# A change to a kernel

A Trainium2 kernel in Tile for eight cores. Each change is traced through the code before it is run; then its result is given, and at the end why.

## The inputs

From the reference program:

~~~python
kernel_name = 'mk_decoder_postln_d1_seqx_r4_33bc7c'
~~~

The reference program's inputs, by name, type and shape, before any split over the cores:

~~~text
x: bfloat16 [16, 256, 256]
ctx_2048: bfloat16 [16, 77, 512]
L0_attn_Wqkv: bfloat16 [256, 768]
L0_attn_Wproj: bfloat16 [256, 256]
L0_attn_bproj: bfloat16 [256]
L0_xattn_w_qkv: bfloat16 [768, 256]
L0_xattn_w_proj: bfloat16 [256, 256]
L0_xattn_b_proj: bfloat16 [256]
L0_ffn_router_w: bfloat16 [8, 256]
L0_ffn_router_b: bfloat16 [8]
L0_ffn_gate_w: bfloat16 [8, 1024, 256]
L0_ffn_up_w: bfloat16 [8, 1024, 256]
L0_ffn_down_w: bfloat16 [8, 256, 1024]
~~~

## The kernel

This version passes the check below.

~~~python
import contextlib
import concourse.bass as bass
import concourse.tile as tile
from concourse import mybir
from concourse.libnrt import PhysicalAddress, get_dma_mask_from_physical, logical_to_physical_core_id
FP32 = mybir.dt.float32
BF16 = mybir.dt.bfloat16
U32 = mybir.dt.uint32
AF = mybir.ActivationFunctionType
ALU = mybir.AluOpType
AX = mybir.AxisListType
B = 2
N = 256
C = 256
H = 16
D = 16
NC = 77
T = 4
E = 8
F = 1024
CAP = 96
MAIN = 64
REM = 32
EPS = 1e-5
NEG = -1e30
GROUPS = [list(range(8))]
def input_shard_spec():
    all8 = ("core_a", "core_b", "hbm")
    return {
        "x": (all8, None, None),
        "ctx_2048": (all8, None, None),
        "L0_ffn_gate_w": (all8, None, None),
        "L0_ffn_up_w": (all8, None, None),
        "L0_ffn_down_w": (all8, None, None),
    }
def first_bits(mask, n):
    out = 0
    for _ in range(n):
        low = mask & -mask
        assert low, "too few engines"
        out |= low
        mask ^= low
    return out
def bc(ap, pos, n):
    v = ap.unsqueeze(pos)
    shape = list(v.shape)
    shape[pos] = n
    return v.to_broadcast(shape)
def kernel(tc, ins, outs):
    nc = tc.nc
    ins = {k: v[tuple(slice(None) for _ in v.shape)] for k, v in ins.items()}
    x, ctx = ins["x"], ins["ctx_2048"]
    out = outs[0][:, :, :]
    wqkv, wproj, bproj = ins["L0_attn_Wqkv"], ins["L0_attn_Wproj"], ins["L0_attn_bproj"]
    wqkv2, wproj2, bproj2 = ins["L0_xattn_w_qkv"], ins["L0_xattn_w_proj"], ins["L0_xattn_b_proj"]
    rw, rb = ins["L0_ffn_router_w"], ins["L0_ffn_router_b"]
    gw, uw, dw = ins["L0_ffn_gate_w"], ins["L0_ffn_up_w"], ins["L0_ffn_down_w"]
    with contextlib.ExitStack() as ctxs, tc.sbuf_pool(name="sb", bufs=1) as sb, tc.psum_pool(name="ps", bufs=1) as ps, \
         tc.manual_schedule(engines={mybir.EngineType.PE, mybir.EngineType.Activation}):
        def tl(name, shape, dt=BF16, tag=None, bufs=1):
            return sb.tile(shape, dt, name=name, tag=tag or name, bufs=bufs)
        def bank(tag, shape, dt=FP32):
            return ps.tile(shape, dt, name=tag, tag=tag, bufs={"sc": 2, "av": 2, "m": 2}[tag])
        queue = []
        now = [0]
        def later(n, fn):
            queue.append((now[0] + n, len(queue), fn))
        def tick():
            now[0] += 1
            while True:
                due = [q for q in queue if q[0] <= now[0]]
                if not due:
                    return
                q = min(due, key=lambda q: q[:2])
                queue.remove(q)
                q[2]()
        def flush():
            while queue:
                tick()
        x_sb = [tl(f"x_sb{b}", [128, 2, C]) for b in range(B)]
        w_qkv = tl("w_qkv", [128, 2, 768])
        nc.sync.dma_start(x_sb[0][:], x[0].rearrange("(u p) c -> p u c", p=128))
        nc.scalar.dma_start(w_qkv[:], wqkv.rearrange("(k p) c -> p k c", p=128))
        nc.sync.dma_start(x_sb[1][:], x[1].rearrange("(u p) c -> p u c", p=128))
        raw = tl("raw", [128, 6144])
        gw_n = raw[:, 0:2048].rearrange("p (k c) -> p k c", c=C)
        uw_n = raw[:, 2048:4096].rearrange("p (k c) -> p k c", c=C)
        dw_n = raw[:, 4096:6144].rearrange("p (k c) -> p k c", c=F)
        nc.sync.dma_start(gw_n, gw.rearrange("e (k p) c -> p (e k) c", p=128))
        nc.scalar.dma_start(uw_n, uw.rearrange("e (k p) c -> p (e k) c", p=128))
        nc.sync.dma_start(dw_n, dw.rearrange("e (k p) c -> p (e k) c", p=128))
        w_proj = tl("w_proj", [128, 2, C])
        nc.scalar.dma_start(w_proj[:], wproj.rearrange("(k p) c -> p k c", p=128))
        bp_bc = tl("bp_bc", [128, C])
        nc.sync.dma_start(bp_bc[:], bproj.partition_broadcast(128))
        w2_n = tl("w2_n", [128, 6, C])
        nc.sync.dma_start(w2_n[:], wqkv2.rearrange("(k p) c -> p k c", p=128))
        ctx_sb = tl("ctx_sb", [NC, B, 512])
        nc.sync.dma_start(ctx_sb[:], ctx.rearrange("b m c -> m b c"))
        wp2_n = tl("wp2_n", [128, 2, C])
        nc.sync.dma_start(wp2_n[:], wproj2.rearrange("(k p) c -> p k c", p=128))
        bp2_bc = tl("bp2_bc", [128, C])
        nc.sync.dma_start(bp2_bc[:], bproj2.partition_broadcast(128))
        rw_n = tl("rw_n", [E, C])
        nc.sync.dma_start(rw_n[:], rw)
        rb_n = tl("rb_n", [1, E])
        nc.sync.dma_start(rb_n[:], rb.unsqueeze(0))
        ones = tl("ones", [128, 128])
        nc.vector.memset(ones[:], 1.0)
        warm = bank("av", [128, 512])
        for _ in range(20):
            nc.tensor.matmul(warm[:, 0:128], ones[:], ones[:], start=True, stop=True)
        ident = tl("ident", [128, 128])
        nc.gpsimd.affine_select(out=ident[:], in_=ones[:], pattern=[[-1, 128]], compare_op=ALU.is_equal,
                                fill=0.0, base=0, channel_multiplier=1)
        hmask = tl("hmask", [128, 8, 64])
        nc.gpsimd.memset(hmask[:], 1.0)
        nc.gpsimd.affine_select(out=hmask[:], in_=hmask[:], pattern=[[-16, 8], [0, 64]], compare_op=ALU.is_ge,
                                fill=0.0, base=0, channel_multiplier=1)
        nc.gpsimd.affine_select(out=hmask[:], in_=hmask[:], pattern=[[16, 8], [0, 64]], compare_op=ALU.is_ge,
                                fill=0.0, base=15, channel_multiplier=-1)
        identf = tl("identf", [128, 128], FP32)
        nc.gpsimd.tensor_copy(identf[:], ident[:])
        neghalf = tl("neghalf", [128, 1], FP32)
        nc.gpsimd.memset(neghalf[:], -0.5)
        KS = [0, 56, 120, 176]
        band = tl("band", [80, 4, 64])
        nc.gpsimd.memset(band[:], 0.0)
        for j in range(4):
            off = KS[j] - 64 * j
            nc.gpsimd.affine_select(out=band[:, j, :], in_=band[:, j, :], pattern=[[1, 64]], compare_op=ALU.is_ge,
                                    fill=NEG, base=8 - off, channel_multiplier=-1)
            nc.gpsimd.affine_select(out=band[:, j, :], in_=band[:, j, :], pattern=[[-1, 64]], compare_op=ALU.is_ge,
                                    fill=NEG, base=8 + off, channel_multiplier=1)
        v1 = [tl(f"v1{b}", [80, 4, H, 17]) for b in range(B)]
        v2 = [tl(f"v2{b}", [128, 2, H, 17]) for b in range(B)]
        ve = tl("ve", [NC, B, H, 17])
        for t_ in (v1[0], v1[1], v2[0], v2[1], ve):
            nc.gpsimd.memset(t_[:].rearrange("p a h e -> p (a h) e")[:, :, 16:17], 1.0)
        upper = tl("upper", [128, 128])
        nc.gpsimd.affine_select(out=upper[:], in_=ones[:], pattern=[[1, 128]], compare_op=ALU.is_gt,
                                fill=0.0, base=0, channel_multiplier=-1)
        iota_e = tl("iota_e", [128, E], FP32)
        nc.gpsimd.iota(iota_e[:], pattern=[[1, E]], base=0, channel_multiplier=0, allow_small_or_imprecise_dtypes=True)
        iota_s = tl("iota_s", [128, CAP])
        nc.gpsimd.iota(iota_s[:], pattern=[[1, CAP]], base=1, channel_multiplier=0, allow_small_or_imprecise_dtypes=True)
        x1b = [tl(f"x1b{b}", [128, 2, C], FP32) for b in range(B)]
        x1h = [tl(f"x1h{b}", [128, 2, C]) for b in range(B)]
        x2h = [tl(f"x2h{b}", [128, 2, C], tag=f"x1h{b}") for b in range(B)]
        x2l = [tl(f"x2l{b}", [128, 2, C]) for b in range(B)]
        w_gu = tl("w_gu", [128, E, 4096])
        early = tl("early", [128, E * 2048], tag="w_dn")
        w_mine = tl("w_mine", [128, 6144])
        w2T = tl("w2T", [128, 2, 768])
        wp2T = tl("wp2T", [128, 2, C])
        rwT = tl("rwT", [128, 2, E], FP32)
        keT = tl("keT", [128, 2, B, NC])
        def ln_stats(src):
            st = tl("st", [128, 6], FP32, bufs=4)
            nc.vector.bn_stats(st[:], src)
            mv = tl("mv", [128, 2], FP32, bufs=4)
            nc.vector.bn_aggr(mv[:], st[:])
            rs = tl("rs", [128, 1], FP32, bufs=4)
            nc.vector.tensor_scalar_add(rs[:], mv[:, 1:2], EPS)
            nc.gpsimd.tensor_tensor(rs[:], rs[:], neghalf[:], op=ALU.pow)
            return mv[:, 0:1], rs[:]
        def normalise(eng, dst, src, mr):
            eng.tensor_scalar(dst, src, mr[0], mr[1], op0=ALU.subtract, op1=ALU.mult)
        def broadcast(dst, src):
            with tc.collective(replica_groups=GROUPS, shared_outs=[dst], sems=1) as cc:
                (recv,) = cc.sems
                inc = cc.remote_dma_broadcast_einops(dst, src, remote_sem=recv, repeat="R p f -> S p R f")
                cc.wait_inc(recv, inc, acquire=[dst])
        def to_rank0(cc, sem, dst, src):
            for arm in tc.SwitchCoreId([mybir.EngineType.Pool]):
                rank = arm.logical % 8
                root = logical_to_physical_core_id(arm.logical - rank, arm.node_id_4)
                pa = PhysicalAddress.from_phys(root, node_id=arm.node_id_4)
                mask = first_bits(get_dma_mask_from_physical(int(arm) % 128, root), 8)
                cc.remote_dma(dst[:, rank], src, remote_sem=sem, pid=pa.pnc, routing_id=pa.rid, dma_engine_mask=mask)
                if rank == 0:
                    cc.wait_inc(sem, 64, acquire=[dst])
        weight_tiles = {}
        def weights():
            for wi, wn in enumerate((gw_n, uw_n)):
                for k in range(2):
                    pt = bank("m", [128, 1024], BF16)
                    for f in range(8):
                        nc.tensor.transpose(pt[:, f * 128:(f + 1) * 128], wn[:, f, k * 128:(k + 1) * 128], ident[:])
                    dst = w_mine[:, wi * 2048 + k * 1024: wi * 2048 + (k + 1) * 1024]
                    (nc.scalar.copy if k else nc.vector.tensor_copy)(dst, pt[:])
                    yield
            broadcast(w_gu[:], w_mine[:, 0:4096])
            for g in range(2):
                pt = bank("m", [128, 1024], BF16)
                for f4 in range(4):
                    f = g * 4 + f4
                    for k in range(2):
                        nc.tensor.transpose(pt[:, f4 * 256 + k * 128: f4 * 256 + (k + 1) * 128],
                                            dw_n[:, k, f * 128:(f + 1) * 128], ident[:])
                dst = w_mine[:, 4096 + g * 1024: 4096 + (g + 1) * 1024]
                (nc.scalar.copy if g else nc.vector.tensor_copy)(dst, pt[:])
                yield
            w_dn = weight_tiles["dn"] = tl("w_dn", [128, E, 2048])
            broadcast(w_dn[:], w_mine[:, 4096:6144])
            yield
        def setup2():
            for b in range(B):
                nc.gpsimd.tensor_copy(ve[:, b, :, 0:16], ctx_sb[:, b, 256:512].rearrange("m (h d) -> m h d", d=16))
            for k in range(2):
                pt = bank("m", [128, 1024], BF16)
                for m in range(6):
                    nc.tensor.transpose(pt[:, m * 128:(m + 1) * 128], w2_n[:, m, k * 128:(k + 1) * 128], ident[:])
                (nc.scalar.copy if k else nc.vector.tensor_copy)(w2T[:, k, :], pt[:, 0:768])
                yield
            pt = bank("m", [128, 1024], BF16)
            for k in range(2):
                for m in range(2):
                    nc.tensor.transpose(pt[:, k * 256 + m * 128:k * 256 + (m + 1) * 128], wp2_n[:, m, k * 128:(k + 1) * 128], ident[:])
                nc.tensor.transpose(pt[:, 512 + k * 8:512 + k * 8 + 8], rw_n[:, k * 128:(k + 1) * 128], ident[0:E, 0:E])
            nc.vector.tensor_copy(wp2T[:].rearrange("p k c -> p (k c)"), pt[:, 0:512])
            nc.vector.tensor_copy(rwT[:].rearrange("p k c -> p (k c)"), pt[:, 512:528])
            yield
            pt = bank("m", [128, 1024], BF16)
            for a in range(2):
                for b in range(B):
                    o = (a * 2 + b) * 128
                    nc.tensor.transpose(pt[:, o:o + NC], ctx_sb[:, b, a * 128:(a + 1) * 128], ident[0:NC, 0:NC])
            ptv = pt[:, 0:512].rearrange("p (a b m) -> p a b m", a=2, b=2)[:, :, :, 0:NC]
            nc.vector.tensor_copy(keT[:], ptv)
            yield
        def to_T(src):
            xT = tl("xT", [128, 2, 256], bufs=2)
            pt = bank("m", [128, 2, 2, 128], BF16)
            for k in range(2):
                for u in range(2):
                    nc.tensor.transpose(pt[:, k, u, :], src[:, u, k * 128:(k + 1) * 128], ident[:])
            nc.vector.tensor_copy(xT[:], pt[:].rearrange("p k u t -> p k (u t)"))
            return xT
        def project_q(xT, w):
            q = tl("q", [128, 2, 256], bufs=2)
            pq = bank("m", [128, 2, 256])
            for a in range(2):
                for k in range(2):
                    nc.tensor.matmul(pq[:, a, :], w[:, k, a * 128:(a + 1) * 128], xT[:, k, :], start=k == 0, stop=k == 1)
            nc.scalar.copy(q[:], pq[:])
            return q
        def per_head(q, b, late=None):
            qm_t = tl("qm", [128, 4096]) if b == 0 else late if late is not None else tl("qm1", [128, 6144], tag="raw")
            qm = qm_t[:, 0:4096].rearrange("p (a h q) -> p a h q", a=2, h=8)
            for a in range(2):
                nc.vector.tensor_mul(qm[:, a].rearrange("p h (r q) -> p h r q", r=4),
                                     bc(q[:, a, :].rearrange("p (r q) -> p r q", r=4), 1, 8), bc(hmask[:], 2, 4))
            return qm
        def project_k(xT, w):
            kT = tl("kT", [128, 2, 256], bufs=2)
            pq = bank("m", [128, 2, 256])
            for a in range(2):
                for k in range(2):
                    nc.tensor.matmul(pq[:, a, :], w[:, k, 256 + a * 128:256 + (a + 1) * 128], xT[:, k, :], start=k == 0, stop=k == 1)
            nc.scalar.copy(kT[:], pq[:])
            return kT
        def attn_tail(av, w, resid, done):
            avv = av[:, 0:H * 17].rearrange("p (h e) -> p h e", e=17)
            rc = tl("rc", [128, H], FP32, bufs=4)
            nc.vector.reciprocal(rc[:], avv[:, :, 16])
            ao = tl("ao", [128, H, 16], bufs=2)
            nc.vector.tensor_mul(ao[:], avv[:, :, 0:16], bc(rc[:], 2, 16))
            def step2():
                pt = bank("m", [128, 2, 128], BF16)
                for k in range(2):
                    nc.tensor.transpose(pt[:, k, :], ao[:].rearrange("p h d -> p (h d)")[:, k * 128:(k + 1) * 128], ident[:])
                aoT = tl("aoT", [128, 2, 128], bufs=2)
                (nc.vector.tensor_copy if w is wp2T else nc.scalar.copy)(aoT[:], pt[:])
                def step3():
                    pp = bank("m", [128, C])
                    for k in range(2):
                        nc.tensor.matmul(pp[:], aoT[:, k, :], w[:, k, :], start=k == 0, stop=k == 1)
                    y = tl("y", [128, C], FP32, bufs=2)
                    nc.vector.tensor_add(y[:], pp[:], resid)
                    done(y, ln_stats(y[:]))
                later(1, step3)
            later(1, step2)
        def p1_proj(b, st):
            for u in range(2):
                nc.gpsimd.tensor_add(x1b[b][:, u, :], x_sb[b][:, u, :], bp_bc[:])
            xT = to_T(x_sb[b])
            yield
            q = project_q(xT, w_qkv)
            if b:
                st["q_all"] = q
            else:
                st["q"] = per_head(q, b)
            yield
            st["k"] = project_k(xT, w_qkv)
            yield
            for jp in range(2):
                pv = bank("m", [128, 2, 256])
                for j2 in range(2):
                    c0 = KS[jp * 2 + j2]
                    for k in range(2):
                        nc.tensor.matmul(pv[0:80, j2, :], xT[:, k, c0:c0 + 80], w_qkv[:, k, 512:768], start=k == 0, stop=k == 1)
                (nc.vector.tensor_copy if jp else nc.scalar.copy)(
                    v1[b][:, 2 * jp:2 * jp + 2, :, 0:16], pv[0:80].rearrange("p j (h d) -> p j h d", d=16))
                yield
        def p1_attn(b, st):
            qT, kT = st["q"], st["k"]
            for jp in range(2):
                cell = {}
                for blk in range(2):
                    sc = bank("sc", [128, 2, 8, 64])
                    for j2 in range(2):
                        j = jp * 2 + j2
                        nc.tensor.matmul(sc[0:80, j2], kT[:, blk, KS[j]:KS[j] + 80], qT[:, blk, :, 64 * j:64 * j + 64],
                                         start=True, stop=False)
                        nc.tensor.matmul(sc[0:80, j2], ident[0:80, 0:80], bc(band[:, j, :], 1, 8), start=False, stop=True)
                    pT = tl("pT", [128, 1024], bufs=3)
                    pv = pT[0:80].rearrange("p (j h q) -> p j h q", j=2, h=8)
                    nc.scalar.activation(pv, sc[0:80], AF.Exp, scale=0.25)
                    def do_av(blk=blk, pv=pv, jp=jp, cell=cell):
                        if blk == 0:
                            cell["av"] = bank("av", [128, 512])
                        av = cell["av"]
                        for h8 in range(8):
                            h = blk * 8 + h8
                            for j2 in range(2):
                                nc.tensor.matmul(av[64 * j2:64 * j2 + 64, h * 17:(h + 1) * 17], pv[:, j2, h8, :],
                                                 v1[b][:, jp * 2 + j2, h, :], start=True, stop=True, tile_position=(0, 64 * j2))
                        if blk == 1:
                            def done(y, mr, u=jp):
                                normalise(nc.vector, x1h[b][:, u, :], y[:], mr)
                                normalise(nc.vector, x1b[b][:, u, :], y[:], mr)
                                nc.gpsimd.tensor_add(x1b[b][:, u, :], x1b[b][:, u, :], bp2_bc[:])
                            attn_tail(av, w_proj, x1b[b][:, jp, :], done)
                    later(2, do_av)
                    tick()
                    yield
        def p2_proj(b, st):
            x1T = to_T(x1h[b])
            yield
            st["q"] = per_head(project_q(x1T, w2T), b)
            yield
            st["k"] = project_k(x1T, w2T)
            yield
            pv = bank("m", [128, 2, 256])
            for u in range(2):
                for k in range(2):
                    nc.tensor.matmul(pv[:, u, :], x1T[:, k, u * 128:(u + 1) * 128], w2T[:, k, 512:768], start=k == 0, stop=k == 1)
            nc.vector.tensor_copy(v2[b][:, :, :, 0:16], pv[:].rearrange("p u (h d) -> p u h d", d=16))
            yield
        def p2_attn(b, st):
            qT, kT = st["q"], st["k"]
            cell = {}
            first = [True, True]
            for kb in range(3):
                kp = NC if kb == 0 else 128
                for blk in range(2):
                    for hh in range(2):
                        sc = bank("sc", [128, 4, 256])
                        lhs = keT[:, blk, b, :] if kb == 0 else kT[:, blk, (kb - 1) * 128:kb * 128]
                        for h2 in range(2):
                            h0 = hh * 4 + h2 * 2
                            nc.tensor.matmul(sc[0:kp, 2 * h2:2 * h2 + 2, :], lhs, qT[:, blk, h0:h0 + 2, :], start=True, stop=True)
                        pT = tl("pT", [128, 1024], bufs=3)
                        nc.scalar.activation(pT[0:kp], sc[0:kp].rearrange("p h q -> p (h q)"), AF.Exp, scale=0.25)
                        def do_av(kb=kb, kp=kp, blk=blk, hh=hh, pT=pT):
                            if not cell:
                                cell["av"] = [bank("av", [128, 512]) for _ in range(2)]
                            for h4 in range(4):
                                h = blk * 8 + hh * 4 + h4
                                vv = ve[:, b, h, :] if kb == 0 else v2[b][:, kb - 1, h, :]
                                for u in range(2):
                                    o = h4 * 256 + u * 128
                                    nc.tensor.matmul(cell["av"][u][:, h * 17:(h + 1) * 17], pT[0:kp, o:o + 128], vv,
                                                     start=first[u], stop=kb == 2, skip_group_check=True)
                                    first[u] = False
                            if kb == 2 and blk == 1 and hh == 1:
                                for u in range(2):
                                    def done(y, mr, u=u):
                                        x2f = tl("x2f", [128, C], FP32, bufs=2)
                                        st["x2f", u] = x2f
                                        normalise(nc.vector, x2f[:], y[:], mr)
                                        nc.gpsimd.tensor_copy(x2h[b][:, u, :], x2f[:])
                                        nc.gpsimd.tensor_sub(x2l[b][:, u, :], x2f[:], x2h[b][:, u, :])
                                    attn_tail(cell["av"][u], wp2T, x1b[b][:, u, :], done)
                        later(2, do_av)
                        tick()
                        yield
        def route(b, st):
            pt = bank("m", [128, 2, 2, 128])
            for u in range(2):
                for k in range(2):
                    nc.tensor.transpose(pt[:, u, k, :], s2[b]["x2f", u][:, k * 128:(k + 1) * 128], identf[:])
            x2T = tl("x2T", [128, 2, 2, 128], FP32)
            (nc.scalar.copy if b else nc.vector.tensor_copy)(x2T[:], pt[:])
            yield
            lgp = bank("m", [128, 2, E])
            for u in range(2):
                nc.tensor.matmul(lgp[:, u, :], ones[0:1, :], rb_n[:], start=True, stop=False)
                for k in range(2):
                    nc.tensor.matmul(lgp[:, u, :], x2T[:, u, k, :], rwT[:, k, :], start=False, stop=k == 1)
            m8 = tl("m8", [128, 2, 8], FP32)
            i8 = tl("i8", [128, 2, 8], U32)
            for u in range(2):
                nc.vector.max(m8[:, u, :], lgp[:, u, :])
                nc.vector.max_index(i8[:, u, :], m8[:, u, :], lgp[:, u, :])
            oh = tl("oh", [128, 2, 2, E], FP32)
            nc.vector.tensor_tensor(oh[:], bc(bc(iota_e[:], 1, 2), 1, 2), bc(i8[:, :, 0:2], 3, E), op=ALU.is_equal)
            oh1, oh2 = oh[:, :, 0, :], oh[:, :, 1, :]
            A = tl("A", [128, 2, E])
            nc.vector.tensor_add(A[:], oh1, oh2)
            yield
            pos = bank("m", [128, 2, E])
            nc.tensor.matmul(pos[:], upper[:], A[:], start=True, stop=False, skip_group_check=True)
            nc.tensor.matmul(pos[:, 1, :], ones[:], A[:, 0, :], start=False, stop=True, skip_group_check=True)
            posm = tl("posm", [128, 2, E])
            nc.vector.scalar_tensor_tensor(posm[:], pos[:], 1.0, A[:], op0=ALU.add, op1=ALU.mult)
            P_t = tl("P_t", [128, 2, 768], tag="w_qkv")
            Pm = P_t[:, :, 0:512].rearrange("p u (e s) -> p u e s", e=E)
            Pr = P_t[:, :, 512:768].rearrange("p u (e s) -> p u e s", e=E)
            for u in range(2):
                nc.vector.tensor_tensor(Pm[:, u], bc(iota_s[:, 0:MAIN], 1, E), bc(posm[:, u, :], 2, MAIN), op=ALU.is_equal)
                nc.vector.tensor_tensor(Pr[:, u], bc(iota_s[:, MAIN:CAP], 1, E), bc(posm[:, u, :], 2, REM), op=ALU.is_equal)
            d = tl("d", [128, 2], FP32)
            nc.gpsimd.tensor_sub(d[:], m8[:, :, 0], m8[:, :, 1])
            th = tl("th", [128, 2], FP32)
            nc.scalar.activation(th[:], d[:], AF.Tanh, scale=0.5)
            gate = tl("gate", [128, 2, E], FP32)
            nc.gpsimd.tensor_sub(gate[:], oh1, oh2)
            nc.gpsimd.tensor_mul(gate[:], gate[:], bc(th[:], 2, E))
            nc.gpsimd.tensor_add(gate[:], gate[:], A[:])
            gateb = tl("gateb", [128, 2, E])
            nc.gpsimd.tensor_scalar_mul(gateb[:], gate[:], 0.5)
            G_t = tl("G_t", [128, 6, C], tag="w2_n")
            G_v = G_t[:].rearrange("p a c -> p (a c)").rearrange("p (u f) -> p u f", u=2)
            Gm = G_v[:, :, 0:512].rearrange("p u (e s) -> p u e s", e=E)
            Gr = G_v[:, :, 512:768].rearrange("p u (e s) -> p u e s", e=E)
            for u in range(2):
                nc.gpsimd.tensor_mul(Gm[:, u], Pm[:, u], bc(gateb[:, u, :], 2, MAIN))
                nc.gpsimd.tensor_mul(Gr[:, u], Pr[:, u], bc(gateb[:, u, :], 2, REM))
            st["G"] = Gm, Gr
            yield
            xg = tl("xg", [128, 2, E, CAP], bufs=2)
            st["xg"] = xg
            for P, n, s0 in ((Pm, MAIN, 0), (Pr, REM, MAIN)):
                for k in range(2):
                    px = bank("m", [128, E, n])
                    for u in range(2):
                        nc.tensor.matmul(px[:], x2h[b][:, u, k * 128:(k + 1) * 128], P[:, u].rearrange("p e s -> p (e s)"),
                                         start=u == 0, stop=u == 1)
                    (nc.vector.tensor_copy if k else nc.scalar.copy)(xg[:, k, :, s0:s0 + n], px[:])
                    yield
        def weights_T(b, st):
            Gm, Gr = st["G"]
            WT_t = tl("WT", [128, 2, 768], tag="WT" if b else "w2T")
            WT = WT_t[:].rearrange("p a c -> p (a c)").rearrange("p (a c) -> p a c", c=256)
            st["WT"] = WT
            for c in range(6):
                pt = bank("m", [128, 256], BF16)
                for u in range(2):
                    src = Gm[:, u, 2 * c:2 * c + 2, :] if c < 4 else Gr[:, u, 4 * (c - 4):4 * (c - 4) + 4, :]
                    nc.tensor.transpose(pt[:, u * 128:(u + 1) * 128], src.rearrange("p e s -> p (e s)"), ident[:])
                (nc.scalar.copy if b else nc.vector.tensor_copy)(WT[:, c, :], pt[:])
                yield
        def ffn(b, st):
            xg = st["xg"]
            cell = {}
            hts = {}
            def scatter(c, ysb, last):
                if not cell:
                    acc = cell["acc"] = bank("av", [128, 2, C])
                    for s, src in enumerate((x2h[b], x2l[b])):
                        nc.tensor.matmul(acc[:].rearrange("p u c -> p (u c)"), ident[:], src[:].rearrange("p u c -> p (u c)"),
                                         start=s == 0, stop=False, skip_group_check=True)
                for u in range(2):
                    nc.tensor.matmul(cell["acc"][:, u, :], st["WT"][:, c, u * 128:(u + 1) * 128], ysb[:],
                                     start=False, stop=last, skip_group_check=True)
            def down(c):
                es = [2 * c, 2 * c + 1] if c < 4 else range(4 * (c - 4), 4 * (c - 4) + 4)
                s0, n = (0, MAIN) if c < 4 else (MAIN, REM)
                yp = bank("m", [128, C])
                for f in range(8):
                    for q, e in enumerate(es):
                        nc.tensor.matmul(yp[n * q:n * q + n, :], hts[e][:, f, s0:s0 + n],
                                         weight_tiles["dn"][:, e, f * 256:(f + 1) * 256],
                                         start=f == 0, stop=f == 7, tile_position=(0, n * q), skip_group_check=True)
                ysb = tl("ysb", [128, C], bufs=2)
                nc.scalar.copy(ysb[:], yp[:])
                later(1, lambda: scatter(c, ysb, c == 5))
            for e in range(E):
                hT = tl("hT", [128, 8, CAP], bufs=6)
                hts[e] = hT
                for f2 in range(2):
                    gu = bank("sc", [128, 2, 512])
                    guv = gu[:, :, 0:4 * CAP].rearrange("p w (q s) -> p w q s", q=4)
                    for w in range(2):
                        for q in range(4):
                            f = f2 * 4 + q
                            for k in range(2):
                                o = w * 2048 + k * 1024 + f * 128
                                nc.tensor.matmul(guv[:, w, q, :], w_gu[:, e, o:o + 128], xg[:, k, e, :], start=k == 0, stop=k == 1)
                    sg = tl("sg", [128, 4, CAP], bufs=2)
                    nc.scalar.activation(sg[:], guv[:, 0], AF.Silu)
                    nc.vector.tensor_mul(hT[:, 4 * f2:4 * f2 + 4, :], sg[:], guv[:, 1])
                    if f2 == 1 and e % 2:
                        later(2, lambda c=e // 2: down(c))
                    if f2 == 1 and e % 4 == 3:
                        later(3, lambda c=4 + e // 4: down(c))
                    tick()
                    yield
            st["cell"] = cell
        def landing(b, st):
            ev_t = tl(f"every{b}", [128, 6144], tag="raw" if b == 0 else "w_mine")
            st["ev"] = ev = ev_t[:, 0:16 * C].rearrange("p (r f) -> p r f", r=8)
            nc.gpsimd.memset(ev, 0.0)
        def finish(b, st):
            acc = st["cell"]["acc"]
            res = tl("res", [128, 2, C], tag=f"x_sb{b}")
            for u in range(2):
                mr = ln_stats(acc[:, u, :])
                normalise(nc.vector, res[:, u, :], acc[:, u, :], mr)
            ev = st["ev"]
            to_rank0(home, home.sems[b], ev, res[:].rearrange("p t c -> p (t c)"))
            ov = out.rearrange("(r b) (u p) c -> b u p r c", b=2, p=128)
            ev4 = ev.rearrange("p r (t c) -> p r t c", c=C)
            for u in range(2):
                (nc.scalar if b and u else nc.sync).dma_start(ov[b, u], ev4[:, :, u, :])
            yield
        s1, s2, s3 = [{}, {}], [{}, {}], [{}, {}]
        def idle(n):
            for _ in range(n):
                yield
        def take(g, n):
            for _ in range(n):
                next(g)
                yield
        def pairs(g):
            for _ in g:
                next(g, None)
                yield
        def chain(*gs):
            for g in gs:
                yield from g
        def interleave(main, side, per=1):
            for _ in main:
                for _ in range(per):
                    next(side, None)
            for _ in side:
                pass
        def run(g, ticks=False):
            for _ in g:
                if ticks:
                    tick()
        run(p1_proj(0, s1[0]))
        wt = weights()
        interleave(p1_attn(0, s1[0]), take(wt, 4))
        run(p1_proj(1, s1[1]), ticks=True)
        s1[1]["q"] = per_head(s1[1]["q_all"], 1, early)
        a1 = p1_attn(1, s1[1])
        interleave(a1, chain(setup2(), wt), 2)
        run(p2_proj(0, s2[0]))
        interleave(p2_attn(0, s2[0]), chain(idle(8), p2_proj(1, s2[1])))
        r0, r1 = route(0, s3[0]), route(1, s3[1])
        interleave(p2_attn(1, s2[1]), chain(idle(6), take(r0, 3)))
        dummy = tl("dummy", [128, 1], FP32)
        nc.scalar.activation(dummy[:], neghalf[:], AF.Silu)
        run(r0)
        w0, w1 = weights_T(0, s3[0]), weights_T(1, s3[1])
        for b in range(B):
            landing(b, s3[b])
        home = ctxs.enter_context(tc.collective(replica_groups=GROUPS, shared_outs=[s3[0]["ev"], s3[1]["ev"]], sems=2))
        interleave(ffn(0, s3[0]), chain(idle(3), pairs(w0), idle(2), take(r1, 2), idle(1), take(r1, 1), idle(1), pairs(r1)))
        interleave(ffn(1, s3[1]), chain(pairs(w1), idle(2), finish(0, s3[0])))
        flush()
        run(finish(1, s3[1]))
        ctxs.close()
~~~

## The check

Each version is built for the chip and then run in the instruction-level simulator with its race detector on. The run must end, and the outputs must be finite and agree with the reference within bounds. A version can fail by a data race, a semaphore race, a deadlock, NaN or inf, wrong values, a read of memory that it has not written, or a refusal by the build. The simulator fills memory that was never written with NaN and refuses most reads of bytes that still belong to an earlier tile. Tile gives a tile its slot at its first write; tiles of one tag take their slots in the order in which the code first writes them, while other ready work may be reordered; a deadlock over slots is found when the kernel is built.

## Change 1, to the kernel above

~~~diff
--- before.py
+++ after.py
@@ -23,6 +23,7 @@
 REM = 32
 EPS = 1e-5
 NEG = -1e30
+RC_MIN, RC_MAX = 1e-25, 1e25
 GROUPS = [list(range(8))]
 def input_shard_spec():
     all8 = ("core_a", "core_b", "hbm")
@@ -132,7 +133,7 @@
                                     fill=NEG, base=8 - off, channel_multiplier=-1)
             nc.gpsimd.affine_select(out=band[:, j, :], in_=band[:, j, :], pattern=[[-1, 64]], compare_op=ALU.is_ge,
                                     fill=NEG, base=8 + off, channel_multiplier=1)
-        v1 = [tl(f"v1{b}", [80, 4, H, 17]) for b in range(B)]
+        v1 = [tl(f"v1{b}", [128, 4, H, 17]) for b in range(B)]
         v2 = [tl(f"v2{b}", [128, 2, H, 17]) for b in range(B)]
         ve = tl("ve", [NC, B, H, 17])
         for t_ in (v1[0], v1[1], v2[0], v2[1], ve):
@@ -260,12 +261,14 @@
                     nc.tensor.matmul(pq[:, a, :], w[:, k, 256 + a * 128:256 + (a + 1) * 128], xT[:, k, :], start=k == 0, stop=k == 1)
             nc.scalar.copy(kT[:], pq[:])
             return kT
-        def attn_tail(av, w, resid, done):
+        rcs = [tl(f"rcs{b}", [128, 4, H], FP32) for b in range(B)]
+        def attn_tail(av, rc, w, resid, done):
             avv = av[:, 0:H * 17].rearrange("p (h e) -> p h e", e=17)
-            rc = tl("rc", [128, H], FP32, bufs=4)
-            nc.vector.reciprocal(rc[:], avv[:, :, 16])
+            nc.vector.reciprocal(rc, avv[:, :, 16])
             ao = tl("ao", [128, H, 16], bufs=2)
-            nc.vector.tensor_mul(ao[:], avv[:, :, 0:16], bc(rc[:], 2, 16))
+            nc.vector.tensor_mul(ao[:], avv[:, :, 0:16], bc(rc, 2, 16))
+            tail_rest(ao, w, resid, done, later)
+        def tail_rest(ao, w, resid, done, lag):
             def step2():
                 pt = bank("m", [128, 2, 128], BF16)
                 for k in range(2):
@@ -279,8 +282,20 @@
                     y = tl("y", [128, C], FP32, bufs=2)
                     nc.vector.tensor_add(y[:], pp[:], resid)
                     done(y, ln_stats(y[:]))
-                later(1, step3)
-            later(1, step2)
+                lag(1, step3)
+            lag(1, step2)
+        x2f = [[None, None], [None, None]]
+        def x1_done(b, u, dst, y, mr):
+            normalise(nc.vector, dst[:, u, :], y[:], mr)
+            normalise(nc.vector, x1b[b][:, u, :], y[:], mr)
+            nc.gpsimd.tensor_add(x1b[b][:, u, :], x1b[b][:, u, :], bp2_bc[:])
+        def x2_done(b, u, y, mr):
+            if x2f[b][u] is None:
+                x2f[b][u] = tl("x2f", [128, C], FP32, bufs=2)
+            f = x2f[b][u]
+            normalise(nc.vector, f[:], y[:], mr)
+            nc.gpsimd.tensor_copy(x2h[b][:, u, :], f[:])
+            nc.gpsimd.tensor_sub(x2l[b][:, u, :], f[:], x2h[b][:, u, :])
         def p1_proj(b, st):
             for u in range(2):
                 nc.gpsimd.tensor_add(x1b[b][:, u, :], x_sb[b][:, u, :], bp_bc[:])
@@ -301,7 +316,7 @@
                     for k in range(2):
                         nc.tensor.matmul(pv[0:80, j2, :], xT[:, k, c0:c0 + 80], w_qkv[:, k, 512:768], start=k == 0, stop=k == 1)
                 (nc.vector.tensor_copy if jp else nc.scalar.copy)(
-                    v1[b][:, 2 * jp:2 * jp + 2, :, 0:16], pv[0:80].rearrange("p j (h d) -> p j h d", d=16))
+                    v1[b][0:80, 2 * jp:2 * jp + 2, :, 0:16], pv[0:80].rearrange("p j (h d) -> p j h d", d=16))
                 yield
         def p1_attn(b, st):
             qT, kT = st["q"], st["k"]
@@ -325,13 +340,9 @@
                             h = blk * 8 + h8
                             for j2 in range(2):
                                 nc.tensor.matmul(av[64 * j2:64 * j2 + 64, h * 17:(h + 1) * 17], pv[:, j2, h8, :],
-                                                 v1[b][:, jp * 2 + j2, h, :], start=True, stop=True, tile_position=(0, 64 * j2))
+                                                 v1[b][0:80, jp * 2 + j2, h, :], start=True, stop=True, tile_position=(0, 64 * j2))
                         if blk == 1:
-                            def done(y, mr, u=jp):
-                                normalise(nc.vector, x1h[b][:, u, :], y[:], mr)
-                                normalise(nc.vector, x1b[b][:, u, :], y[:], mr)
-                                nc.gpsimd.tensor_add(x1b[b][:, u, :], x1b[b][:, u, :], bp2_bc[:])
-                            attn_tail(av, w_proj, x1b[b][:, jp, :], done)
+                            attn_tail(av, rcs[b][:, jp, :], w_proj, x1b[b][:, jp, :], lambda y, mr, u=jp: x1_done(b, u, x1h[b], y, mr))
                     later(2, do_av)
                     tick()
                     yield
@@ -376,21 +387,96 @@
                                     first[u] = False
                             if kb == 2 and blk == 1 and hh == 1:
                                 for u in range(2):
-                                    def done(y, mr, u=u):
-                                        x2f = tl("x2f", [128, C], FP32, bufs=2)
-                                        st["x2f", u] = x2f
-                                        normalise(nc.vector, x2f[:], y[:], mr)
-                                        nc.gpsimd.tensor_copy(x2h[b][:, u, :], x2f[:])
-                                        nc.gpsimd.tensor_sub(x2l[b][:, u, :], x2f[:], x2h[b][:, u, :])
-                                    attn_tail(cell["av"][u], wp2T, x1b[b][:, u, :], done)
+                                    attn_tail(cell["av"][u], rcs[b][:, 2 + u, :], wp2T, x1b[b][:, u, :], lambda y, mr, u=u: x2_done(b, u, y, mr))
                         later(2, do_av)
                         tick()
                         yield
+        def guard(b):
+            rc = rcs[b][:].rearrange("p a h -> p (a h)")
+            ge = tl("rc_ge", [128, 64], FP32)
+            nc.vector.tensor_scalar(ge[:], rc, RC_MIN, None, op0=ALU.is_ge)
+            ok = tl("rc_ok", [128, 64])
+            nc.vector.scalar_tensor_tensor(ok[:], rc, RC_MAX, ge[:], op0=ALU.is_le, op1=ALU.mult)
+            pk = bank("m", [128, 64])
+            nc.tensor.matmul(pk[0:1, :], ones[:, 0:1], ok[:], start=True, stop=True)
+            n_ok = tl("n_ok", [1, 1], mybir.dt.int32)
+            nc.vector.tensor_reduce(n_ok[:], pk[0:1, :], axis=AX.X, op=ALU.min)
+            yield
+            flag = nc.values_load(n_ok[0:1, 0:1], min_val=0, max_val=128)
+            with tc.If(flag < 128):
+                true_max(b)
+            yield
+        def true_max(b):
+            now_ = lambda n, fn: fn()
+            tag, bufs = ("pT", 3) if b else ("hT", 6)
+            width = {"pT": 1024, "hT": 768}[tag]
+            def scratch(name, cols, dt):
+                t = tl(name, [128, width // (2 if dt == FP32 else 1)], dt, tag=tag, bufs=bufs)
+                return t[:, 0:cols]
+            def heads(kT, qm, u, ctx, mask):
+                ao = tl("ao", [128, H, 16], bufs=2)
+                nk = 256 + (NC if ctx else 0)
+                chunks = [(0, 128), (128, 128)] + ([(256, NC)] if ctx else [])
+                for blk in range(2):
+                    with tc.For_i(0, 8) as h:
+                        sc = bank("sc", [128, 512])
+                        lhs = qm[:, blk, bass.ds(h, 1), u * 128:(u + 1) * 128].rearrange("p o q -> p (o q)")
+                        nc.tensor.matmul(sc[:, 0:256], lhs, kT[:, blk, :], start=True, stop=True)
+                        if ctx:
+                            nc.tensor.matmul(sc[:, 256:nk], lhs, keT[:, blk, b, :], start=True, stop=True)
+                        s_sb = scratch("s_sb", nk, FP32)
+                        if mask is None:
+                            nc.vector.tensor_copy(s_sb, sc[:, 0:nk])
+                        else:
+                            nc.vector.tensor_add(s_sb, sc[:, 0:nk], mask[:, u, :])
+                        mx = tl("mx", [128, 1], FP32)
+                        nc.vector.tensor_reduce(mx[:], s_sb, axis=AX.X, op=ALU.max)
+                        nc.vector.tensor_scalar_mul(mx[:], mx[:], -0.25)
+                        p_sb = scratch("p_sb", nk, BF16)
+                        nc.scalar.activation(p_sb, s_sb, AF.Exp, bias=mx[:], scale=0.25)
+                        pt = bank("m", [128, 3, 128], BF16)
+                        for i, (c0, n) in enumerate(chunks):
+                            nc.tensor.transpose(pt[0:n, i, :], p_sb[:, c0:c0 + n], ident[:])
+                        pT = scratch("p_T", 384, BF16).rearrange("p (i q) -> p i q", i=3)
+                        nc.vector.tensor_copy(pT[:, 0:2, :], pt[:, 0:2, :])
+                        if ctx:
+                            nc.vector.tensor_copy(pT[0:NC, 2, :], pt[0:NC, 2, :])
+                        ov = bank("m", [128, 17])
+                        for i, (c0, n) in enumerate(chunks):
+                            vs = v2[b][:, i] if i < 2 else ve[:, b]
+                            nc.tensor.matmul(ov[:], pT[0:n, i, :], vs[0:n, bass.ds(h + blk * 8, 1), :].rearrange("p o d -> p (o d)"),
+                                             start=i == 0, stop=i == len(chunks) - 1)
+                        ri = tl("ri", [128, 1], FP32)
+                        nc.vector.reciprocal(ri[:], ov[:, 16:17])
+                        nc.vector.tensor_scalar_mul(ao[:, bass.ds(h + blk * 8, 1), :].rearrange("p o d -> p (o d)"), ov[:, 0:16], ri[:])
+                return ao
+            def attention(src, w, w_out, ctx, mask, done):
+                xT = to_T(src)
+                qm = per_head(project_q(xT, w), 0)
+                kT = project_k(xT, w)
+                pv = bank("m", [128, 2, 256])
+                for u in range(2):
+                    for k in range(2):
+                        nc.tensor.matmul(pv[:, u, :], xT[:, k, u * 128:(u + 1) * 128], w[:, k, 512:768], start=k == 0, stop=k == 1)
+                nc.vector.tensor_copy(v2[b][:, :, :, 0:16], pv[:].rearrange("p u (h d) -> p u h d", d=16))
+                for u in range(2):
+                    ao = heads(kT, qm, u, ctx, mask)
+                    tail_rest(ao, w_out, x1b[b][:, u, :], lambda y, mr, u=u: done(u, y, mr), now_)
+            mask = tl("bandq", [128, 2, 256], FP32, tag="x2T")
+            nc.gpsimd.memset(mask[:], 0.0)
+            for u in range(2):
+                nc.gpsimd.affine_select(out=mask[:, u, :], in_=mask[:, u, :], pattern=[[1, 256]], compare_op=ALU.is_ge,
+                                        fill=NEG, base=8 - 128 * u, channel_multiplier=-1)
+                nc.gpsimd.affine_select(out=mask[:, u, :], in_=mask[:, u, :], pattern=[[-1, 256]], compare_op=ALU.is_ge,
+                                        fill=NEG, base=8 + 128 * u, channel_multiplier=1)
+                nc.gpsimd.tensor_add(x1b[b][:, u, :], x_sb[b][:, u, :], bp_bc[:])
+            attention(x_sb[b], w_qkv, w_proj, False, mask, lambda u, y, mr: x1_done(b, u, x2h[b], y, mr))
+            attention(x2h[b], w2T, wp2T, True, None, lambda u, y, mr: x2_done(b, u, y, mr))
         def route(b, st):
             pt = bank("m", [128, 2, 2, 128])
             for u in range(2):
                 for k in range(2):
-                    nc.tensor.transpose(pt[:, u, k, :], s2[b]["x2f", u][:, k * 128:(k + 1) * 128], identf[:])
+                    nc.tensor.transpose(pt[:, u, k, :], x2f[b][u][:, k * 128:(k + 1) * 128], identf[:])
             x2T = tl("x2T", [128, 2, 2, 128], FP32)
             (nc.scalar.copy if b else nc.vector.tensor_copy)(x2T[:], pt[:])
             yield
@@ -410,22 +496,30 @@
             A = tl("A", [128, 2, E])
             nc.vector.tensor_add(A[:], oh1, oh2)
             yield
-            pos = bank("m", [128, 2, E])
-            nc.tensor.matmul(pos[:], upper[:], A[:], start=True, stop=False, skip_group_check=True)
+            pos_t = bank("m", [128, 4, E])
+            pos = pos_t[:, 0:2, :]
+            nc.tensor.matmul(pos, upper[:], A[:], start=True, stop=False, skip_group_check=True)
             nc.tensor.matmul(pos[:, 1, :], ones[:], A[:, 0, :], start=False, stop=True, skip_group_check=True)
-            posm = tl("posm", [128, 2, E])
-            nc.vector.scalar_tensor_tensor(posm[:], pos[:], 1.0, A[:], op0=ALU.add, op1=ALU.mult)
-            P_t = tl("P_t", [128, 2, 768], tag="w_qkv")
-            Pm = P_t[:, :, 0:512].rearrange("p u (e s) -> p u e s", e=E)
-            Pr = P_t[:, :, 512:768].rearrange("p u (e s) -> p u e s", e=E)
+            for u in range(2):
+                nc.tensor.matmul(pos_t[0:1, 2, :], ones[:, 0:1], A[:, u, :], start=u == 0, stop=u == 1, skip_group_check=True)
+            posm = tl("posm", [128, 2, E], bufs=2)
+            nc.vector.scalar_tensor_tensor(posm[:], pos, 1.0, A[:], op0=ALU.add, op1=ALU.mult)
+            Pm_t = tl("Pm_t", [128, 4, H, 17], tag="v10")
+            Pr_t = tl("Pr_t", [128, 4, H, 17], tag="v11")
+            Pm = Pm_t[:].rearrange("p a h d -> p (a h d)")[:, 0:1024].rearrange("p (u e s) -> p u e s", u=2, e=E)
+            Pr = Pr_t[:].rearrange("p a h d -> p (a h d)")[:, 0:512].rearrange("p (u e s) -> p u e s", u=2, e=E)
             for u in range(2):
                 nc.vector.tensor_tensor(Pm[:, u], bc(iota_s[:, 0:MAIN], 1, E), bc(posm[:, u, :], 2, MAIN), op=ALU.is_equal)
                 nc.vector.tensor_tensor(Pr[:, u], bc(iota_s[:, MAIN:CAP], 1, E), bc(posm[:, u, :], 2, REM), op=ALU.is_equal)
+            cnt = tl("cnt", [1, E + 1], mybir.dt.int32, bufs=2)
+            nc.vector.tensor_copy(cnt[:, 0:E], pos_t[0:1, 2, :])
+            nc.vector.tensor_reduce(cnt[:, E:E + 1], pos_t[0:1, 2, :], axis=AX.X, op=ALU.max)
+            st["cnt"], st["posm"] = cnt, posm
             d = tl("d", [128, 2], FP32)
             nc.gpsimd.tensor_sub(d[:], m8[:, :, 0], m8[:, :, 1])
             th = tl("th", [128, 2], FP32)
             nc.scalar.activation(th[:], d[:], AF.Tanh, scale=0.5)
-            gate = tl("gate", [128, 2, E], FP32)
+            gate = st["gate"] = tl("gate", [128, 2, E], FP32, bufs=2)
             nc.gpsimd.tensor_sub(gate[:], oh1, oh2)
             nc.gpsimd.tensor_mul(gate[:], gate[:], bc(th[:], 2, E))
             nc.gpsimd.tensor_add(gate[:], gate[:], A[:])
@@ -452,15 +546,20 @@
                     yield
         def weights_T(b, st):
             Gm, Gr = st["G"]
-            WT_t = tl("WT", [128, 2, 768], tag="WT" if b else "w2T")
-            WT = WT_t[:].rearrange("p a c -> p (a c)").rearrange("p (a c) -> p a c", c=256)
-            st["WT"] = WT
+            if b:
+                WT_t = tl("WT", [128, 6, 256])
+                WTc = [WT_t[:, c, :] for c in range(6)]
+            else:
+                WTm = tl("WTm", [128, 4, 256], tag="x1b0")
+                WTr = tl("WTr", [128, 2, 256], tag="xT", bufs=2)
+                WTc = [WTm[:, c, :] for c in range(4)] + [WTr[:, c, :] for c in range(2)]
+            st["WT"] = WTc
             for c in range(6):
                 pt = bank("m", [128, 256], BF16)
                 for u in range(2):
                     src = Gm[:, u, 2 * c:2 * c + 2, :] if c < 4 else Gr[:, u, 4 * (c - 4):4 * (c - 4) + 4, :]
                     nc.tensor.transpose(pt[:, u * 128:(u + 1) * 128], src.rearrange("p e s -> p (e s)"), ident[:])
-                (nc.scalar.copy if b else nc.vector.tensor_copy)(WT[:, c, :], pt[:])
+                (nc.scalar.copy if b else nc.vector.tensor_copy)(WTc[c], pt[:])
                 yield
         def ffn(b, st):
             xg = st["xg"]
@@ -473,7 +572,7 @@
                         nc.tensor.matmul(acc[:].rearrange("p u c -> p (u c)"), ident[:], src[:].rearrange("p u c -> p (u c)"),
                                          start=s == 0, stop=False, skip_group_check=True)
                 for u in range(2):
-                    nc.tensor.matmul(cell["acc"][:, u, :], st["WT"][:, c, u * 128:(u + 1) * 128], ysb[:],
+                    nc.tensor.matmul(cell["acc"][:, u, :], st["WT"][c][:, u * 128:(u + 1) * 128], ysb[:],
                                      start=False, stop=last, skip_group_check=True)
             def down(c):
                 es = [2 * c, 2 * c + 1] if c < 4 else range(4 * (c - 4), 4 * (c - 4) + 4)
@@ -487,7 +586,45 @@
                 ysb = tl("ysb", [128, C], bufs=2)
                 nc.scalar.copy(ysb[:], yp[:])
                 later(1, lambda: scatter(c, ysb, c == 5))
+            def overflow():
+                most = nc.values_load(st["cnt"][0:1, E:E + 1], min_val=0, max_val=N)
+                with tc.If(most > CAP):
+                    xT = to_T(x2h[b])
+                    with tc.For_i(0, E) as e:
+                        n = nc.values_load(st["cnt"][0:1, bass.ds(e, 1)], min_val=0, max_val=N)
+                        with tc.If(n > CAP):
+                            hO_t = tl("hO", [128, 4096], tag="qm")
+                            hO = hO_t[:, 0:2048].rearrange("p (f t) -> p f t", f=8)
+                            for f2 in range(4):
+                                gu = bank("sc", [128, 2, 2, 256])
+                                for w in range(2):
+                                    for q in range(2):
+                                        for k in range(2):
+                                            o = w * 2048 + k * 1024 + (f2 * 2 + q) * 128
+                                            nc.tensor.matmul(gu[:, w, q, :], w_gu[:, bass.ds(e, 1), o:o + 128].rearrange("p o f -> p (o f)"),
+                                                             xT[:, k, :], start=k == 0, stop=k == 1)
+                                sg = tl("sgO", [128, 1024], tag="pT", bufs=3)
+                                sv = sg[:, 0:512].rearrange("p (q t) -> p q t", q=2)
+                                nc.scalar.activation(sv, gu[:, 0], AF.Silu)
+                                nc.vector.tensor_mul(hO[:, 2 * f2:2 * f2 + 2, :], sv, gu[:, 1])
+                            for u in range(2):
+                                yp = bank("m", [128, C])
+                                for f in range(8):
+                                    nc.tensor.matmul(yp[:], hO[:, f, u * 128:(u + 1) * 128],
+                                                     weight_tiles["dn"][:, bass.ds(e, 1), f * 256:(f + 1) * 256].rearrange("p o c -> p (o c)"),
+                                                     start=f == 0, stop=f == 7)
+                                yo = tl("yO", [128, 1024], tag="pT", bufs=3)
+                                nc.scalar.copy(yo[:, 0:C], yp[:])
+                                go = tl("go", [128, 1], FP32)
+                                nc.vector.tensor_scalar(go[:], st["posm"][:, u, bass.ds(e, 1)], float(CAP), 0.5, op0=ALU.is_gt, op1=ALU.mult)
+                                nc.vector.tensor_mul(go[:], go[:], st["gate"][:, u, bass.ds(e, 1)])
+                                dg = tl("dg", [128, 1024], tag="pT", bufs=3)
+                                nc.vector.tensor_scalar_mul(dg[:, 0:128], ident[:], go[:])
+                                nc.tensor.matmul(cell["acc"][:, u, :], dg[:, 0:128], yo[:, 0:C], start=False, stop=False,
+                                                 skip_group_check=True)
             for e in range(E):
+                if e == 6:
+                    overflow()
                 hT = tl("hT", [128, 8, CAP], bufs=6)
                 hts[e] = hT
                 for f2 in range(2):
@@ -560,8 +697,9 @@
         interleave(a1, chain(setup2(), wt), 2)
         run(p2_proj(0, s2[0]))
         interleave(p2_attn(0, s2[0]), chain(idle(8), p2_proj(1, s2[1])))
+        g0, g1 = guard(0), guard(1)
         r0, r1 = route(0, s3[0]), route(1, s3[1])
-        interleave(p2_attn(1, s2[1]), chain(idle(6), take(r0, 3)))
+        interleave(p2_attn(1, s2[1]), chain(idle(5), take(g0, 2), take(r0, 3)))
         dummy = tl("dummy", [128, 1], FP32)
         nc.scalar.activation(dummy[:], neghalf[:], AF.Silu)
         run(r0)
@@ -569,7 +707,7 @@
         for b in range(B):
             landing(b, s3[b])
         home = ctxs.enter_context(tc.collective(replica_groups=GROUPS, shared_outs=[s3[0]["ev"], s3[1]["ev"]], sems=2))
-        interleave(ffn(0, s3[0]), chain(idle(3), pairs(w0), idle(2), take(r1, 2), idle(1), take(r1, 1), idle(1), pairs(r1)))
+        interleave(ffn(0, s3[0]), chain(idle(3), pairs(w0), idle(1), take(g1, 2), take(r1, 2), idle(1), take(r1, 1), idle(1), pairs(r1)))
         interleave(ffn(1, s3[1]), chain(pairs(w1), idle(2), finish(0, s3[0])))
         flush()
         run(finish(1, s3[1]))
~~~

### Trace

1. The hunks in order.
- Constants `RC_MIN, RC_MAX` are added.
- `v1` grows from 80 to 128 partitions, and its copy and matmul now slice `[0:80]`.
- `rcs{b}` [128,4,16] FP32 replaces `rc`. `attn_tail` is split into itself and `tail_rest`, and `x1_done`, `x2_done` and the table `x2f` replace the closures.
- `guard` (tiles `rc_ge`, `rc_ok`, `n_ok`, one `m` bank, an If) and `true_max` (tags `hT`/`pT`, `x2T`, `qm`, `xT`, `q`, `kT`, banks `sc` and `m`) are new.
- `route`: `pos_t` [128,4,E], the P tiles move to tags `v10`/`v11`, `cnt` is new, and `posm` and `gate` get two buffers.
- `weights_T`: for b=0, tags `x1b0` and `xT` replace `w2T`.
- `ffn`: `overflow()` at e==6.
- Drivers: `g0` and `g1` enter the side chains.

2. Is every column of `rcs[0]` written before `guard(0)`? p1 writes columns 0 and 1, p2 columns 2 and 3. The last `do_av` of `p2_attn(0)` is queued with `later(2, ...)` before its own tick, so it is due on tick 1 of `p2_attn(1)`; step2 follows on tick 2, step3 and `x2_done` on tick 3. `idle(5)` uses side calls 1–5, so `g0` starts after tick 6. All 64 columns and `x2f[0]` exist by then.

3. The same for b=1. The tail ends on tick 3 of `ffn(0)`. The side chain is idle 1–3, `pairs(w0)` 4–6, idle 7, `g1` 8–9, `r1` 10–11. The guard reads finished data, and the route follows the guard. `r0` has already read `x2f[0]`, so the two buffers of `x2f` are free for b=1.

4. Guard operands. `ok` is 0 or 1 in bf16; the matmul with `ones[:, 0:1]` gives a [1,64] count in PSUM, at most 128. The min goes to an int32 SBUF tile on VectorE, which may read PSUM. `max_val=128` holds. No GpSimd operand is in PSUM. With ordinary denominators each count is 128, so the body is skipped; it must still build.

5. Do the weights survive until `true_max(1)`? It reads `w_qkv`, `w2T`, `w_proj`, `wp2T`, `x_sb[1]`, `x1b[1]`, `keT` and `ve`. The old later users of `w_qkv` (`P_t`) and `w2T` (`WT` for b=0) are moved away. `res` takes `x_sb1` only in `finish(1)`. `WTm` takes `x1b0`, last read in `true_max(0)`. None of these bytes is lost.

6. P tiles in `v10`/`v11`: a slot holds 4*16*17 = 1088 bf16; Pm needs 1024 and Pr 512. `v1[1]` is last read by a `do_av` on tick 1 of `p2_attn(0)`; `route(0)` writes Pr in `p2_attn(1)`. The widened partitions 80–127 are written only in column 16 and, because of `[0:80]`, never read as `v1`.

7. `WTm` is 4*256*2 = 2048 B, like `x1b0` with 2*256*4. `WTr` is 1024 B, like `xT`. Could `WTr` starve `xT`? `WTr` holds one of two slots through `ffn(0)`; `true_max(1)` and `overflow` each need one `xT` at a time, and the first attention's `xT` has all its readers issued before the second's first write. With slots taken from a free pool, the second slot serves them all.

8. Scratch in `true_max(0)`: one `pT` tile may await its queued `do_av`, so three scratch names there would block, but b=0 uses `hT` (6 buffers, none written yet). For b=1, `pT` is free since tick 1 of `ffn(0)`. Widths: s_sb needs 333 FP32 of 384; p_sb 333 of 768; p_T 384 of 768. `qm` was last read by `p2_attn(0)`, and batch 1 uses `raw`.

9. PSUM. `sc` is 2 banks × 2, `av` 2 and `m` 2: eight. `sc` [128,512] and `gu` [128,2,2,256] fit 4 KiB, and each matmul stays in one bank. In `heads` the `m` tiles pt and ov alternate, each read before the loop turns. No `av` is asked for inside the Ifs.

10. `pos_t[0:1, 2, :]` starts with `start=u == 0` in the bank holding pos. That clears written bits of quadrant 0 after both pos matmuls. The Trainium skill's PSUM page says bits are cleared, not data, and nothing accumulates into pos again. The `av` outputs of the 17-column head groups in `p1_attn` rely on the same property. cnt is at most 256.

11. Does `cell["acc"]` exist at `overflow`? For e=1, f2=1 (tick 4), `down(0)` is due on tick 5 and its scatter on tick 6; e==6 begins at tick 13. The added matmul uses `start=False`, and the scatter of c=5 still comes last. `cnt`, `posm` and `gate` have two buffers, and `r1` at calls 10–11 does not write them yet, so those of batch 0 stand until tick 13. `mask` shares `x2T` at 2048 B each, used in order mask, x2T, mask, x2T.

12. Arithmetic of the cold paths. `mask` keeps k ≥ q−8 and k ≤ q+8, matching `band`. The bias is −0.25·max. In `overflow`, `go` is 0.5·gate where posm > 96, matching `gateb`, and tokens above CAP are absent from Pm and Pr, so nothing is counted twice.

13. SBUF per partition. Large tiles: w_gu 65536, w_dn 32768, raw and w_mine 24576, hT 9216, qm 8192, xg 6144, pT 6144. The remaining tags before the new ones add about 58496 B, total 211072. New tiles: rcs 512, ge 256, ok 128, cnt 128, four small ones of 32, i.e. 1152. The sum is 212224, against about 212,800: about 600 B spare, and `rc` (256 B) is already left out. It fits, narrowly.

14. Control flow. `home` is open while `overflow`'s If and loop are traced; whether the builder minds is not printed, and the Trainium skill does not say. `SwitchCoreId` already branches in that region. No core's wait on another core stands in one of the new Ifs.

15. No fault was found. The riskiest new accesses are the moved tags, above all `WTr` beside `xT`, closed by `bufs=2` with one live `xT`; the about 600 B of space comes next. The forecast is a pass, with residual risk in building loops inside Ifs.

Verdict before the run: it passes the check (chance of passing: 73 in 100).

### Result

The version deadlocked.

~~~text
concourse.bass_interp.DeadlockException: Deadlock detected!
Tile every0_1623 (needed by I-1624, InstMemset from kernel.py::652) is waiting for a slot of tag 'raw' of pool 'sb' (bufs=1); all of that tag's slots are held by qm1_846.
Tile kT_1085 (needed by I-1051, BassTileConditionalBlock from kernel.py::406) is waiting for a slot of tag 'kT' (without tag= or offset=, a tile's tag is its name) of pool 'sb' (bufs=2); only 1 of that tag's slots is held (by kT_862), but this control-flow block can't start until as many are free as its body uses.
If the tiles on a line above must be live at the same time, raise bufs= for their tag or give some of them another tag.
Core 0, ins I-1485, InstMatmult from kernel.py::374 deadlocked waiting for instruction I-1144, InstMatmult from kernel.py::424 to start in instruction I-1485
Core 0, ins I-1485, InstMatmult from kernel.py::374 deadlocked waiting for instruction I-1229, InstMatmult from kernel.py::424 to start in instruction I-1485
Core 0, ins I-1485, InstMatmult from kernel.py::374 deadlocked waiting for instruction I-1051, BassTileConditionalBlock from kernel.py::406 to start in instruction I-1485
Core 0, ins I-1486, InstMatmult from kernel.py::374 deadlocked waiting for instruction I-1144, InstMatmult from /op
~~~

## Trying a fix

The message says the block at line 406, `with tc.If(flag < 128)` of `guard(0)`, cannot start: `kT` has bufs=2 and `kT_862` holds one slot. The body calls `attention` twice, so `project_k` makes two `kT` tiles and both slots must be free. `kT_862` comes from `p2_proj(1)`; `p2_attn(1)` still reads it after `take(g0, 2)` places the block. Those PE instructions, likely I-1485, stand behind the block. The `every0` line follows, as `qm1_846` waits for the same readers. The message is cut. `guard(1)` repeats the slip: `WTr` holds one of two `xT` slots until the last scatter, while the body makes two. A repair must let each body need one slot per tag. A third `kT` buffer needs 1024 B against the trace's spare of about 600 B, so both attentions should rewrite one tile.

~~~diff
--- before.py
+++ after.py
@@ -231,6 +231,7 @@
             nc.vector.tensor_copy(keT[:], ptv)
             yield
-        def to_T(src):
-            xT = tl("xT", [128, 2, 256], bufs=2)
+        def to_T(src, xT=None):
+            if xT is None:
+                xT = tl("xT", [128, 2, 256], bufs=2)
             pt = bank("m", [128, 2, 2, 128], BF16)
             for k in range(2):
@@ -254,6 +255,7 @@
                                      bc(q[:, a, :].rearrange("p (r q) -> p r q", r=4), 1, 8), bc(hmask[:], 2, 4))
             return qm
-        def project_k(xT, w):
-            kT = tl("kT", [128, 2, 256], bufs=2)
+        def project_k(xT, w, kT=None):
+            if kT is None:
+                kT = tl("kT", [128, 2, 256], bufs=2)
             pq = bank("m", [128, 2, 256])
             for a in range(2):
@@ -452,7 +454,7 @@
                 return ao
             def attention(src, w, w_out, ctx, mask, done):
-                xT = to_T(src)
+                xT = to_T(src, cold_xT)
                 qm = per_head(project_q(xT, w), 0)
-                kT = project_k(xT, w)
+                kT = project_k(xT, w, cold_kT)
                 pv = bank("m", [128, 2, 256])
                 for u in range(2):
@@ -463,4 +465,6 @@
                     ao = heads(kT, qm, u, ctx, mask)
                     tail_rest(ao, w_out, x1b[b][:, u, :], lambda y, mr, u=u: done(u, y, mr), now_)
+            cold_xT = tl("xT", [128, 2, 256], bufs=2)
+            cold_kT = tl("kT", [128, 2, 256], bufs=2)
             mask = tl("bandq", [128, 2, 256], FP32, tag="x2T")
             nc.gpsimd.memset(mask[:], 0.0)
~~~

Each `true_max` body now makes one `kT` and one `xT`, so the free slot beside `kT_862`, and later beside `WTr`, is enough. The second attention rewrites the tiles only after the first has read them, an ordinary dependency in program order. The SBUF total is unchanged. `overflow` also makes a single `xT`. The residual risk is another tag held across a block, or a refusal in the nested loops that this deadlock hid; a pass is more likely than not. Chance of passing: 72 in 100.

The patched version passed the check.

The pass confirms that the shared `kT` removes the reported deadlock. That `guard(1)` would have stalled on `xT` comes from the code; no run tested that hunk alone, and the patched version was not run on a chip. It cures the fault and keeps the whole change, giving up only separate tiles on the cold path. "one slot per tag" is too wide: it holds for `kT` and `xT`, while the body still requests several `m`, `q` and `ao` tiles.

## Why change 1 failed

The rule comes from the message: a control-flow block starts only when as many slots of a tag are free as its body uses, and two tiles used one after the other counted as two. Before the change no `tc.If` stood among the readers of batch 1's K tile. Each `kT` took its slot at its own first write, so two slots served the straight-line code.

On a chip. The build stops while the instructions are being ordered, so no program exists and nothing reaches a chip.

The trace in hindsight. No step counted `kT`. Step 8 tested the `pT` and `hT` slots of `true_max` and step 7 the `xT` slots, but the `bufs=2` tile of `project_k`, requested twice in a block placed amid live readers, was passed over. The printed `take(g0, 2)` and the two `attention(...)` calls showed it.

Step 7 also fails: "the second slot serves them all" let the body's two `xT` tiles take one slot in turn. Under the message's rule the block of `guard(1)` needs both, while `WTr` holds one until the late scatters of `ffn(0)`. A second deadlock there is likely, but no run showed it; the patched version removes the ground for it with one `xT` in the body.

Step 15's claim that `WTr` beside `xT` is "closed by `bufs=2`" falls with step 7. Step 14 asked about control flow inside the open collective and about waits that depend on a branch, not about what the block itself must acquire before it starts.

To carry over. When a `tc.If` is inserted between uses of live tiles, count for every tag how many of its slots the body uses and how many slots are still held by tiles that the body does not use and whose remaining uses must come after it, for instance on a manually ordered engine. The body never uses more slots than `bufs`, however many tiles it requests: the patched body requests four `ao` tiles with `bufs=2` and passed. Sequential tiles inside the body do not necessarily count as one.
